# A change to a kernel

A Trainium2 kernel in raw Bass. Each change is traced through the code before it is run; then its result is given, and at the end why.

## The inputs

From the reference program:

~~~python
kernel_name = 'mk_decoder_preln_d2_seqx_r8_1ef056'
~~~

The reference program's inputs, by name, type and shape:

~~~text
x: float32 [4, 256, 128]
ctx_1024: float32 [4, 256, 128]
mask_BxS2_bk0: bool [4, 256]
L0_attn_in_proj_w: float32 [128, 772]
L0_attn_conv_w: float32 [512, 1, 4]
L0_attn_conv_b: float32 [512]
L0_attn_dt_bias: float32 [4]
L0_attn_A_log: float32 [4]
L0_attn_D: float32 [4]
L0_attn_norm_w: float32 [256]
L0_attn_out_proj_w: float32 [256, 128]
L0_xattn_ln_x_w: float32 [128]
L0_xattn_ln_x_b: float32 [128]
L0_xattn_ln_l_w: float32 [128]
L0_xattn_ln_l_b: float32 [128]
L0_xattn_Wq: float32 [128, 512]
L0_xattn_Wkv: float32 [128, 1024]
L0_xattn_q_scale: float32 [64]
L0_xattn_k_scale: float32 [64]
L0_xattn_Wo: float32 [512, 128]
L0_xattn_ln_o_w: float32 [128]
L0_xattn_ln_o_b: float32 [128]
L0_ffn_wf: float32 [128, 128]
L0_ffn_uf: float32 [128, 128]
L0_ffn_bf: float32 [128]
L0_ffn_wi: float32 [128, 128]
L0_ffn_ui: float32 [128, 128]
L0_ffn_bi: float32 [128]
L0_ffn_wc: float32 [128, 128]
L0_ffn_uc: float32 [128, 128]
L0_ffn_bc: float32 [128]
L0_ffn_wo: float32 [128, 128]
L0_ffn_uo: float32 [128, 128]
L0_ffn_bo: float32 [128]
L0_ffn_in_c: float32 [128]
L1_attn_qw: float16 [128, 128]
L1_attn_kw: float16 [128, 128]
L1_attn_vw: float16 [128, 128]
L1_attn_ow: float16 [128, 128]
L1_xattn_wq: float32 [128, 128]
L1_xattn_wk: float32 [128, 128]
L1_xattn_wv: float32 [128, 128]
L1_xattn_wo: float32 [128, 128]
L1_ffn_gate_w: float32 [16, 128]
L1_ffn_ws_in: float32 [128, 128]
L1_ffn_vs_in: float32 [128, 128]
L1_ffn_ws_out: float32 [128, 128]
L1_ffn_e_win: float32 [16, 128, 64]
L1_ffn_e_vin: float32 [16, 128, 64]
L1_ffn_e_wout: float32 [16, 64, 128]
~~~

## The kernel

This version passes the check below. Parts that the changes do not touch are left out, as marked.

~~~python
from contextlib import ExitStack
import concourse.bass as bass
from concourse import mybir
F32 = mybir.dt.float32
F16 = mybir.dt.float16
BF16 = mybir.dt.bfloat16
U8 = mybir.dt.uint8
U32 = mybir.dt.uint32
I32 = mybir.dt.int32
ALU = mybir.AluOpType
ACT = mybir.ActivationFunctionType
AX = mybir.AxisListType
P = 128
B = 4
S = 256
D = 128
NT = B * S // P
EPS = 1e-5
MH = 4
MC = 4
TAPS = 4
XH = 8
XD = 64
XC = 4
AH = 16
AD = 8
TOPC = 5
E = 16
TOPE = 4
HC = 9
PADE = E + 4
SPEC_M = [("in_w", 772), ("conv_w", 16), ("conv_b", 4), ("dt_bias", 4), ("a_log", 4), ("skip", 2), ("norm_w", 2), ("out_w", 256)]
SPEC_X = [("lnx_w", 1), ("lnx_b", 1), ("lnl_w", 1), ("lnl_b", 1), ("q_scale", 1), ("k_scale", 1), ("wq", 512), ("wkv", 1024), ("wo", 512),
          ("lno_w", 128), ("lno_b", 128), ("q_scale_row", 64), ("k_scale_row", 64)]
SPEC_F = [("wf", 128), ("uf", 128), ("wi", 128), ("ui", 128), ("wc", 128), ("uc", 128), ("wo", 128), ("uo", 128),
          ("bf", 1), ("bi", 1), ("bc", 1), ("bo", 1), ("in_c", 1)]
SPEC_A = [("qw", 128), ("kw", 128), ("vw", 128), ("ow", 128)]
SPEC_C = [("wq", 128), ("wk", 128), ("wv", 128), ("wo", 128)]
SPEC_E = [("gate", 16), ("ws_in", 128), ("vs_in", 128), ("e_win", 1024), ("e_vin", 1024), ("w_out", 1152)]
SPEC_K = [("ident", 128), ("ones", 128), ("tri", 128), ("gmask", 384), ("dft", 768), ("idft", 512), ("keep", 1), ("sixteen", 1),
          ("jmod", 8), ("bd", 128), ("permute", 128)]
SPEC_R = [("cos", 256), ("sin", 256)]
SPEC_H = [("ident", 128), ("selq1", 512), ("selq2", 512), ("selk1", 512), ("selk2", 512)]
SPEC_B = [("ident", 128), ("mask_row", 224), ("mask_col", 224), ("expand", 1024)]
def width(spec):
    return sum(n for _, n in spec)
def columns(tile, spec):
    at, out = 0, {}
    for name, n in spec:
        out[name] = tile[:, at:at + n]
        at += n
    return out
class Uses:
    def __init__(self, first):
        self.first = first
        self.number = {}
    def add(self, key):
        assert key not in self.number, key
        self.number[key] = len(self.number)
        return self.number[key]
def decoder(nc, io):
    ctx = ExitStack()
    with ctx:
        def sb(name, shape, dt=F32):
            return ctx.enter_context(nc.sbuf_tensor(name, shape, dt))[:]
        def sem(name):
            return ctx.enter_context(nc.semaphore(name))
        ps = ctx.enter_context(nc.psum_tensor("ps", [P, 8 * 512], F32))
        for_act, for_vec = Uses(0), Uses(4)
        def pbank(uses, key, n=512):
            b = uses.first + uses.number[key] % 4
            return ps[:, b * 512:b * 512 + n]
        def two_banks(uses, first, second):
            assert uses.number[second] == uses.number[first] + 1
            b = uses.first + uses.number[first] % 4
            if uses.number[first] % 4 < 3:
                return [(ps[:, b * 512:(b + 2) * 512].rearrange("p (g n) -> p g n", g=2), slice(0, 2))]
            return [(pbank(uses, key).unsqueeze(1), slice(k, k + 1)) for k, key in enumerate((first, second))]
# ... lines 79 to 81 left out
        ident = K["ident"]
# ... lines 83 to 94 left out
        XTOP = 13664
        WA = 24128
        WB = 12800
        regA, regB = sb("regA", [P, WA]), sb("regB", [P, WB])
        class Carve:
            def __init__(self, region, size, at=0):
                self.region, self.size, self.at = region, size, at
            def f32(self, n):
                a = self.region[:, self.at:self.at + n]
                self.at += n
                assert self.at <= self.size, (self.at, self.size)
                return a
            def f16(self, n):
                return self.f32(n // 2).bitcast(F16)
            def bf16(self, n):
                return self.f32(n // 2).bitcast(BF16)
# ... lines 111 to 154 left out
        A1, C1, R, KH, KB = columns(w_a, SPEC_A), columns(w_c, SPEC_C), columns(w_r, SPEC_R), columns(w_h, SPEC_H), columns(w_b, SPEC_B)
# ... lines 156 to 167 left out
        qh = a.f16(2 * 2 * 1024).rearrange("p (k s t) -> p k s t", k=2, s=2)
        qst = a.f16(2 * 4 * 1024).rearrange("p (v j t) -> p v j t", v=2, j=4)
        kst = a.f16(4 * 1024).rearrange("p (j t) -> p j t", j=4)
        sixteen = a.f32(1)
        mx = a.f32(B * 2 * 16).rearrange("p (b q j g) -> p b q j g", b=B, q=2, j=4)
        mneg = a.f16(2 * 2 * 4 * 128).rearrange("p (v q j c) -> p v q j c", v=2, q=2, j=4)
# ... lines 174 to 178 left out
        pT1 = a.f32(3 * 1536).rearrange("p (v g n) -> p v g n", v=3, g=4)
# ... lines 180 to 210 left out
        G = columns(w_e, SPEC_E)
# ... lines 212 to 218 left out
        act_full, act_free, vec_full, vec_free = sem("act_full"), sem("act_free"), sem("vec_full"), sem("vec_free")
        ln_var, ln_rstd, ln_rows, x_ready = sem("ln_var"), sem("ln_rstd"), sem("ln_rows"), sem("x_ready")
        ln6_var, ln6_rstd, ln6_rows = sem("ln6_var"), sem("ln6_rstd"), sem("ln6_rows")
        def norm_count(k, b):
            return b + 1 if k == 6 else 4 * k + b + 1
# ... lines 224 to 227 left out
        LN = {"mamba": 0, "ctx": 1, "lat": 2, "rec": 3, "attn": 4, "corr": 5, "moe": 6}
        ROW = {0: 0, 1: 1, 2: 0, 3: 1, 4: 0, 5: 1, 6: 0}
        ORDER = []
# ... lines 231 to 237 left out
        def each(step, s, b):
            return [(step, s, 2 * b), (step, s, 2 * b + 1)]
# ... lines 240 to 245 left out
        FIRST = {0: [("out", 1, 0), ("gain", 1, 0)], 2: [("latent", 1, 0)], 4: [("back", 2, 0)], 6: [("rows2", 2, 0)], 8: [("latent", 2, 0)],
                 10: [("out", 3, 0), ("gain", 3, 0)], 16: [("latent", 3, 0)]}
        LAST = {0: each("head", 0, 1), 1: [("rows2", 1, 0), ("front", 2, 0)] + each("value", 1, 0), 2: [("grow", 2, 0)] + each("turn", 0, 1) + each("sum", 0, 1),
# ... lines 249 to 274 left out
        UNIT, ROOT = {}, {}
# ... lines 276 to 280 left out
        assert [key for step, *key in ORDER if step == "sum"] == [list(key) for key in UNIT]
        aside = [urow[0][:, 4:8, :].rearrange("p t n -> p (t n)"), urow[1][:, 0:4, :].rearrange("p t n -> p (t n)")]
        late = [yg.rearrange("p c n -> p (c n)"), ysq.rearrange("p c n -> p (c n)")]
        def row_of(s, tile):
            def place(s, tile):
                return 0 if s == 2 or s == 0 and tile >= 4 else 1 if tile < 4 else 2, tile % 2
            before = [key for key in UNIT if UNIT[key] < UNIT[s, tile] and place(*key) == place(s, tile)]
            kind, v = place(s, tile)
            return (hrows[:, v, :], aside[v], late[v])[kind], before[-1] if before else None
        AORDER = [("scores", 0, 0), ("rows4", 1, 0), ("scores", 0, 1), ("scores", 1, 0), ("turn4", 1, 0), ("scores", 1, 1), ("qk", 1, 0)]
        AORDER += [("scores", 2, 0), ("corr_vo", 0, 0), ("lead", 1, 0), ("scores", 2, 1), ("qk", 1, 1), ("corr_vo", 1, 0), ("scores", 3, 0)]
        AORDER += [("av", 2, 0), ("lead", 1, 1), ("scores", 3, 1), ("av", 3, 0)]
        for n in range(4 * B + 5):
            b, i = n // 4, n % 4
            if 0 <= n - 2 < 4 * B:
                AORDER.append(("pv", (n - 2) // 4, (n - 2) % 4))
            if 0 <= n - 3 < 4 * B:
                AORDER.append(("back", (n - 3) // 4, (n - 3) % 4))
            if n >= 8 and i == 0:
                AORDER.append(("out", b - 2, 0))
            if b < B and i == 0:
                AORDER.append(("stack", b, 0))
            if b < B:
                AORDER.append(("scores", n + 4, 0))
            if n < 2:
                AORDER.append(("st", 1, n))
            if 12 <= n < 16:
                AORDER.append((("rows5", "queries", "delays", "mix")[n - 12], 0, 0))
            if b < B:
                AORDER.append(("scores", n + 4, 1))
            if n >= 4 and i == 3:
                AORDER.append(("turn", b - 1, 0))
            if 12 <= n < 19:
                AORDER.append((("turn5", "spectra", "weights", "out5", "rows6", "turn6", "logits")[n - 12], 0, 0))
        EORDER = [("rows5", 1, 0), ("up", 0, 8), ("turn5", 1, 0), ("up", 0, 0), ("queries", 1, 0), ("up", 0, 1), ("choose", 0, 0), ("spectra", 1, 0)]
        EORDER += [("up", 0, 2), ("delays", 1, 0), ("up", 0, 3), ("weights", 1, 0), ("up", 0, 4), ("choice", 0, 0), ("mix", 1, 0), ("up", 0, 5)]
        EORDER += [("out5", 1, 0), ("up", 0, 6), ("weigh", 0, 0), ("rows6", 1, 0), ("up", 0, 7)] + [("weigh", 0, c) for c in (1, 2, 3)]
        EORDER += [("turn6", 1, 0)] + [("weigh", 0, c) for c in (4, 5, 6, 7)] + [("logits", 1, 0), ("up", 1, 8), ("choose", 1, 0), ("down", 0, 0)]
        EORDER += [("up", 1, 0), ("down", 0, 1), ("up", 1, 1), ("choice", 1, 0), ("up", 1, 2)]
        EORDER += [step for c in range(3, 8) for step in (("weigh", 1, c - 3), ("up", 1, c))]
        EORDER += [("weigh", 1, c) for c in (5, 6, 7)] + [("down", 1, 2), ("down", 1, 3)]
        LORDER = AORDER + EORDER
        def rows_of(n, gp):
            return [(n // 4, n % 4, g) for g in (2 * gp, 2 * gp + 1)] if n < 4 * B else []
        def columns_of(n, gp):
            return [(n // 4 - 1, n % 4, g) for g in (2 - 2 * gp, 3 - 2 * gp)] if n >= 4 else []
        da_ready, conv_ready, w_ready, gated, ysq_ready = sem("da_ready"), sem("conv_ready"), sem("w_ready"), sem("gated"), sem("ysq_ready")
        tap_ready, qkc_ready = sem("tap_ready"), sem("qkc_ready")
        dt_abs, dt_log, ea_ready = sem("dt_abs"), sem("dt_log"), sem("ea_ready")
        decay_ready, msq_ready, rms_ready = sem("decay_ready"), sem("msq_ready"), sem("rms_ready")
        sq_ready, ssq_ready, rnk_ready, query_ready = sem("sq_ready"), sem("ssq_ready"), sem("rnk_ready"), sem("query_ready")
        mask_ready, shift_ready = sem("mask_ready"), sem("shift_ready")
        ovar_ready, orstd_ready = sem("ovar_ready"), sem("orstd_ready")
        cell_ready, gates_ready, halves_ready = sem("cell_ready"), sem("gates_ready"), sem("halves_ready")
        rope_ready, lead_ready, wa_ready, mneg_zero, mneg_ready, va1_ones = sem("rope_ready"), sem("lead_ready"), sem("wa_ready"), sem("mneg_zero"), sem("mneg_ready"), sem("va1_ones")
# ... lines 336 to 340 left out
        def _(pe):
            def act_bank(key):
                n = for_act.add(key)
                if n >= 4:
                    pe.wait_ge(act_free, n - 3)
                return pbank(for_act, key)
            def vec_bank(key):
                n = for_vec.add(key)
                if n >= 4:
                    pe.wait_ge(vec_free, n - 3)
                return pbank(for_vec, key)
            def act_has(key):
                pe.wait_ge(act_free, for_act.number[key] + 1)
            def vec_has(key):
                pe.wait_ge(vec_free, for_vec.number[key] + 1)
            def rows_turn(k, b):
                pe.wait_ge(ln6_rows if k == 6 else ln_rows, norm_count(k, b))
                t = act_bank(("uT", k, b))
                for hf in range(2):
                    last = pe.transpose(t[:, hf * P:(hf + 1) * P], urow[ROW[k]][:, 2 * b + hf, :], ident)
                last.then_inc(act_full, 1)
            def values(s, tile):
                if s == 0:
                    act_has(("uT", 1, tile // 2))
                else:
                    vec_has(("uT", 2, tile // 2))
                t = act_bank(("xv", s, tile))
                pe.matmul(t, (cnT, uT[0])[s][:, tile // 2, tile % 2 * P:(tile % 2 + 1) * P], X0["wkv"][:, 512:1024],
                          start=True, stop=True).then_inc(act_full, 1)
            def head_rows(s, tile):
                u = UNIT[s, tile]
                if s == 0:
                    act_has(("uT", 1, tile // 2))
                else:
                    vec_has(("uT", 2, tile // 2))
                t = vec_bank(("kr", u)) if s else act_bank(("kr", u))
                w = X0["wq"] if s == 2 else X0["wkv"][:, 0:512]
                pe.matmul(t, (uT[0] if s else cnT)[:, tile // 2, tile % 2 * P:(tile % 2 + 1) * P], w, start=True, stop=True)\
                  .then_inc(vec_full if s else act_full, 1)
            def head_turn(s, tile):
                u = UNIT[s, tile]
# ... lines 382 to 389 left out
                for c in range(XC):
                    last = pe.transpose(t[:, c * P:(c + 1) * P], row[:, c * P:(c + 1) * P], ident)
                last.then_inc(act_full, 1)
            def half_values(b, c, s):
                t = vec_bank(("pv", b, c, s))[:, 0:256]
                for kt in range(4):
                    of = vac[:, 2 * b + kt, :] if kt < 2 else val[:, b % 2 * 2 + kt - 2, :]
                    for g in range(4):
                        at = (4 * c + g) * XD + 32 * s
                        last = pe.matmul(t[32 * g:32 * g + 32, :], of[:, at:at + 32], pT[4 * c + g][:, kt, :],
                                         start=(kt == 0), stop=(kt == 3))
                last.then_inc(vec_full, 1)
            def corr_rows(name, b):
                t = act_bank(("cr", name, b))
                for hf in range(2):
                    src = (uT[1] if name == "q" else cT)[:, b, hf * P:(hf + 1) * P]
                    last = pe.matmul(t[:, hf * P:(hf + 1) * P], src, C1["w" + name], start=True, stop=True)
                last.then_inc(act_full, 1)
            def corr_vo(bp):
                t = act_bank(("vo", bp))
                for i in range(2):
                    for hf in range(2):
                        at = (2 * i + hf) * P
                        last = pe.matmul(t[:, at:at + P], vr[:, hf, 2 * bp + i, :], C1["wo"], start=True, stop=True)
                last.then_inc(act_full, 1)
            def spectrum(f):
                t = act_bank(("fk", f))
                for hf in range(2):
                    at = hf * 384 + f * P
                    last = pe.matmul(t, K["dft"][:, at:at + P], kr[:, hf, :, :], start=(hf == 0), stop=(hf == 1))
                last.then_inc(act_full, 1)
# ... lines 421 to 430 left out
            for kind, b, c in ORDER:
# ... lines 432 to 561 left out
                elif kind == "gates":
# ... lines 563 to 566 left out
                    for o, w in ((fi[:, 0:256], "wf"), (fi[:, 256:512], "wi"), (g[:, 0:256], "wc")):
                        last = pe.matmul(o, F[w], uT[1][:, b, :], start=False, stop=True, skip_group_check=True)
                    last.then_inc(act_full, 2)
            pe.wait_ge(cell_ready, B + 1)
            for p in range(2):
                for t in range(2):
                    last = pe.matmul(pbank(for_act, ("h", p))[:, t * 256:(t + 1) * 256], uh[:, 3, :], cell[:, 0, :], start=False, stop=True,
                                     skip_group_check=True)
                last.then_inc(act_full, 1)
            for b in range(B):
                act_has(("h", b // 2))
# ... lines 578 to 581 left out
            def queries_keys(p, k):
                act_has(("uT", 4, 2 * p + 1))
                for s, w in enumerate((wa32, wrot)):
                    t = vec_bank(("qk", p, k, s))
                    pe.matmul(t, w[:, k * P:(k + 1) * P], uT[0][:, 2 * p:2 * p + 2, :], start=True, stop=True).then_inc(vec_full, 1)
            def attn_values(b):
                t = act_bank(("av", b))
                for hf in range(2):
                    last = pe.matmul(t[:, hf * P:(hf + 1) * P], uT[0][:, b, hf * P:(hf + 1) * P], wa32[:, 256:384], start=True, stop=True)
                last.then_inc(act_full, 1)
            def spread(p, k):
                pe.wait_ge(lead_ready, 2 * p + k + 1)
                pe.wait_ge(*((rest_ready, k + 1) if p else (first_rest, k + 1)))
                by_vec = (p, k) == (0, 1)
                for j in range(4):
                    t = vec_bank(("st", p, k, j)) if by_vec else act_bank(("st", p, k, j))
                    for s in range(2):
                        sel = KH[("selq1", "selq2", "selk1", "selk2")[2 * k + s]][:, j * P:(j + 1) * P]
                        last = pe.matmul(t, sel, qh[:, k, s, p * 512:(p + 1) * 512], start=(s == 0), stop=(s == 1))
                    last.then_inc(vec_full if by_vec else act_full, 1)
            for b in range(B):
                corr_rows("v", b)
# ... lines 604 to 616 left out
            for kind, b, i in LORDER:
                p, c, pair = b, i, (2 * b, 2 * b + 1)
                n, at = 4 * b + i, b * S
                if kind == "scores":
                    first, second = rows_of(b, i), columns_of(b, i)
                    if first and b < 4 and i == 0:
                        act_has(("st", 0, 0, b))
                        vec_has(("st", 0, 1, b))
                    elif first and b == 8 and i == 0:
                        act_has(("st", 1, 1, 3))
                    if second and b % 4 == 0 and i == 0:
                        act_has(("st2", second[0][0], 1))
                    rows = [vec_bank(("row", *key)) for key in first]
                    cols = [act_bank(("col", *key)) for key in second]
                    for banks, keys, at, name in ((rows, first, P, "mask_row"), (cols, second, 0, "mask_col")):
                        for t, (bb, j, g) in zip(banks, keys):
                            r = slice(32 * g, 32 * g + 32)
                            for c in range(4):
                                pe.matmul(t[32 * c:32 * c + 32, at:at + 2 * P].rearrange("p (m k) -> p m k", m=2), KB["ident"][r, r],
                                          KB[name][r, 96 - 32 * c:224 - 32 * c].unsqueeze(1).broadcast_to([32, 2, P]),
                                          start=True, stop=False, skip_group_check=True)
# ... lines 638 to 643 left out
                    for t, (bb, j, g) in zip(rows, first):
                        r, at = slice(32 * g, 32 * g + 32), bb * S
                        pe.matmul(t[:, S:S + P], qst[r, 0, j, at:at + P], kst[r, j, at:at + P], start=False, stop=True,
                                  skip_group_check=True).then_inc(vec_full, 1)
                    for t, (bb, j, g) in zip(cols, second):
                        r, at = slice(32 * g, 32 * g + 32), bb * S
                        pe.matmul(t[:, 0:P], kst[r, j, at + P:at + S], qst[r, 1, j, at + P:at + S], start=False, stop=True,
                                  skip_group_check=True).then_inc(act_full, 1)
                elif kind == "stack":
                    pe.wait_ge(mneg_ready, b + 1)
                    for jj in range(2):
                        t = act_bank(("st2", b, jj)).rearrange("p (j q) -> p j q", j=2)
                        for j in (2 * jj, 2 * jj + 1):
                            o = t[:, j % 2, :]
                            pe.matmul(o, KH["selq1"][:, j * P:(j + 1) * P], qh[:, 0, 0, at:at + S], start=True, stop=False, skip_group_check=True)
                            pe.matmul(o, KH["selq2"][:, j * P:(j + 1) * P], qh[:, 0, 1, at:at + S], start=False, stop=False, skip_group_check=True)
                            for qt in range(2):
                                last = pe.matmul(o[:, qt * P:(qt + 1) * P], mneg[:, b % 2, qt, j, :], KH["ident"], start=False, stop=True,
                                                 skip_group_check=True)
                        last.then_inc(act_full, 1)
                elif kind == "pv":
                    act_has(("col", b, i, 1))
                    if n == 0:
                        pe.wait_ge(va1_ones, 1)
                    t = act_bank(("apv", b, i))
                    for g in range(4):
                        o, h, prob = t[32 * g:32 * g + 32, 0:S], 4 * i + g, pT1[:, n % 3, g, :]
                        pe.matmul(o, va1[:, 2 * b, h, :], prob[:, P:3 * P], start=True, stop=False)
                        last = pe.matmul(o[:, P:S], va1[:, 2 * b + 1, h, :], prob[:, 0:P], start=False, stop=True)
                    last.then_inc(act_full, 1)
                elif kind == "back":
                    act_has(("apv", b, i))
# ... lines 676 to 679 left out
                elif kind == "turn":
                    vec_has(("aback", b, 3))
                    t = act_bank(("oT1", b))
                    for qt in range(2):
                        last = pe.transpose(t[:, qt * P:(qt + 1) * P], or1[:, b % 2, qt, :], ident)
                    last.then_inc(act_full, 1)
                elif kind == "out":
                    act_has(("oT1", b))
# ... lines 688 to 724 left out
                elif kind == "mix":
                    pe.wait_ge(mbd_ready, p + 1)
                    t = act_bank(("mix", p))
                    for b in pair:
                        last = pe.matmul(t[:, b % 2 * P:(b % 2 + 1) * P], mbd[:, b, :, :].rearrange("p h j -> p (h j)"), K["permute"],
                                         start=True, stop=True)
                    last.then_inc(act_full, 1)
                elif kind == "out5":
                    act_has(("mix", p))
# ... lines 734 to 740 left out
                elif kind == "logits":
# ... lines 742 to 745 left out
                    for tile in range(4):
                        last = pe.matmul(t[:, tile * E:(tile + 1) * E], uT[0][:, 2 * p + tile // 2, tile % 2 * P:(tile % 2 + 1) * P],
                                         G["gate"], start=True, stop=True)
                    last.then_inc(act_full, 1)
                elif kind == "up":
                    w1, w3 = (G["e_win"][:, c * P:(c + 1) * P], G["e_vin"][:, c * P:(c + 1) * P]) if c < 8 else (G["ws_in"], G["vs_in"])
# ... lines 752 to 764 left out
                        last = pe.transpose(t[0:48, tile * P:(tile + 1) * P], comb3[:, 4 * p + tile, :, :].rearrange("p s e -> p (s e)"), KB["ident"])
# ... lines 766 to 776 left out
        def _(act):
            steps = 0
            def after(ins):
                nonlocal steps
                steps += 1
                ins.then_inc(act_step, 1)
                act.wait_ge(act_step, steps)
            def full(key):
                act.wait_ge(act_full, for_act.number[key] + 1)
            def vec_bank_full(key):
                act.wait_ge(vec_full, for_vec.number[key] + 1)
            def vec_bank_read(key):
                act.wait_ge(vec_free, for_vec.number[key] + 1)
            def copy_out(key, dst, src, scale=1.0):
                full(key)
                act.activation(dst, src, ACT.Copy, scale=scale).then_inc(act_free, 1)
            def copy_uT(k, b):
                copy_out(("uT", k, b), uT[ROW[k]][:, b, :], pbank(for_act, ("uT", k, b), S))
            def values(s, tile):
                key = ("xv", s, tile)
                full(key)
                act.activation(val[:, tile % 4, :] if s else vac[:, tile, :], pbank(for_act, key), ACT.Copy,
                               scale=maskf[:, tile:tile + 1] if s == 0 else 1.0).then_inc(act_free, 1)
# ... lines 800 to 813 left out
            def head_turned(s, tile):
                u = UNIT[s, tile]
                at = (tile % 4 if s else tile) * P
                if s == 2 and tile == 0:
                    act.wait_ge(qkc_ready, 1)
                copy_out(("kT", u), (kc, kl, qT)[s][:, :, at:at + P], pbank(for_act, ("kT", u)).rearrange("p (c t) -> p c t", c=XC),
                         scale=qkc[:, 0:1] if s == 2 else 1.0)
            def corr_rows(name, b):
                copy_out(("cr", name, b), {"q": qr, "k": kr, "v": vr}[name][:, :, b, :],
                         pbank(for_act, ("cr", name, b), 256).rearrange("p (h n) -> p h n", h=2))
            def corr_vo(bp):
                copy_out(("vo", bp), vo[:, 2 * bp:2 * bp + 2, :], pbank(for_act, ("vo", bp)).rearrange("p (b n) -> p b n", b=2))
            def spectrum(f):
                copy_out(("fk", f), pr[:, f, :], pbank(for_act, ("fk", f)))
            def attn_values(b):
                copy_out(("av", b), va1[:, 2 * b:2 * b + 2, :, 0:AD], pbank(for_act, ("av", b), 256).rearrange("p (t h d) -> p t h d", t=2, h=AH))
            def lead(p, k):
                act.wait_ge(rope_ready, 2 * p + k + 1)
                act.activation(qh[:, k, 0, p * 512:(p + 1) * 512], rot[:, k, 0, :], ACT.Copy).then_inc(lead_ready, 1)
            def spread(p, k):
                for j in range(4):
                    key = ("st", p, k, j)
                    if k == 0:
                        copy_out(key, qst[:, 0, j, p * 512:(p + 1) * 512], pbank(for_act, key))
                    else:
                        full(key)
                        act.activation(kst[:, j, p * 512:(p + 1) * 512], pbank(for_act, key), ACT.Identity, bias=K["sixteen"]).then_inc(act_free, 1)
# ... lines 841 to 847 left out
            for kind, b, c in ORDER:
                h = c
                if kind == "in" and c >= 2:
                    key, k = ("in", b, c), c - 2
                    vec_bank_full(key)
                    act.activation(xc[:, k, b * 512:(b + 1) * 512], pbank(for_vec, key), ACT.Identity, bias=M["conv_b"][:, k:k + 1],
                                   scale=M["conv_w"][:, 4 * k + 3:4 * k + 4]).then_inc(tap_ready, 1)
                elif kind == "silu":
                    vec_bank_read(("in", b, c))
# ... lines 857 to 875 left out
                elif kind == "grow":
                    vec_bank_read(("bc", b, 1))
                    act.activation(eL[:, b % 2, :, :], eL[:, b % 2, :, :], ACT.Exp).then_inc(decay_ready, 1)
                elif kind == "back":
                    act.wait_ge(gated, b + 1)
# ... lines 881 to 908 left out
                elif kind == "gates":
# ... lines 910 to 915 left out
                    act.activation(gat[:, b % 2, 0, :], fi[:, 0:256], ACT.Tanh, bias=halfb[:, 0:1], scale=0.5)
                    act.activation(gat[:, b % 2, 1, :], fi[:, 256:512], ACT.Tanh, bias=halfb[:, 1:2], scale=0.5).then_inc(act_free, 1)
                    act.activation(gat[:, b % 2, 2, :], pbank(for_act, ("g", b), 256), ACT.Tanh, bias=F["bc"]).then_inc(act_free, 1)
            for p in range(2):
# ... lines 920 to 929 left out
            lead(0, 1)
            for b in range(2):
                attn_values(b)
            spread(0, 0)
            used = []
            for kind, b, i in LORDER:
                p, c, pair = b, i, (2 * b, 2 * b + 1)
                n = 4 * b + i
                if kind == "stack":
                    for jj in range(2):
                        copy_out(("st2", b, jj), qst[:, 1, 2 * jj:2 * jj + 2, b * S:(b + 1) * S],
                                 pbank(for_act, ("st2", b, jj)).rearrange("p (j q) -> p j q", j=2))
                elif kind == "scores" and columns_of(b, i):
                    first, second = [("col", *key) for key in columns_of(b, i)]
                    full(second)
                    for scores, of in two_banks(for_act, first, second):
                        g = first[3] + of.start
                        act.activation(pT1[:, (b - 4) % 3, g:g + of.stop - of.start, :], scores[:, :, 0:3 * P], ACT.Exp, scale=1.0 / 11.3125)\
                           .then_inc(act_free, of.stop - of.start)
                elif kind == "pv":
                    if n >= 2:
                        vec_bank_full(("aback", (n - 2) // 4, (n - 2) % 4))
                    copy_out(("apv", b, i), oc1[:, n % 2, :], pbank(for_act, ("apv", b, i), 256))
                elif kind == "turn":
                    if b >= 2:
                        vec_bank_full(("out4", b - 2))
                    copy_out(("oT1", b), oT1[:, b % 2, :], pbank(for_act, ("oT1", b), 256))
# ... lines 957 to 970 left out
                elif kind == "weights":
                    act.wait_ge(corr_diff, p + 1)
                    act.activation(tope[:, 2 * p:2 * p + 2, 0:TOPC], delta[:, 2 * p:2 * p + 2, 0:TOPC], ACT.Exp).then_inc(corr_exp, 1)
                elif kind == "mix":
                    full(("mix", p))
# ... lines 976 to 981 left out
                elif kind == "logits":
                    full(("gl", p))
                    act.activation(gex[:, 4 * p:4 * p + 4, :], pbank(for_act, ("gl", p), 4 * E).rearrange("p (t e) -> p t e", t=4), ACT.Exp,
                                   scale=-1.0).then_inc(act_free, 1)
                elif kind == "up":
                    key = ("hin", p, c)
# ... lines 988 to 993 left out
        def _(vec):
            steps = 0
            def after(ins):
                nonlocal steps
                steps += 1
                ins.then_inc(vec_step, 1)
                vec.wait_ge(vec_step, steps)
            def full(key):
                vec.wait_ge(vec_full, for_vec.number[key] + 1)
            def own(key):
                vec.wait_ge(vec_free, for_vec.number[key] + 1)
            def act_read(key):
                vec.wait_ge(act_free, for_act.number[key] + 1)
            def var(k, b, src):
                vec.bn_stats(stats[:, k, 2 * b, :], src[:, 2 * b, :])
                after(vec.bn_stats(stats[:, k, 2 * b + 1, :], src[:, 2 * b + 1, :]))
                vec.bn_aggr(mv[:, k, 2 * b, :], stats[:, k, 2 * b, :])
                vec.bn_aggr(mv[:, k, 2 * b + 1, :], stats[:, k, 2 * b + 1, :]).then_inc(ln6_var if k == 6 else ln_var, 1)
            def rows(k, b, src):
                vec.wait_ge(ln6_rstd if k == 6 else ln_rstd, norm_count(k, b))
                for t in (2 * b, 2 * b + 1):
                    last = vec.tensor_scalar(urow[ROW[k]][:, t, :], src[:, t, :], mv[:, k, t, 0:1], rstd[:, k, t:t + 1],
                                             ALU.subtract, ALU.mult)
                last.then_inc(ln6_rows if k == 6 else ln_rows, 1)
            def residual(key, b):
                full(key)
                xb = x[:, 2 * b:2 * b + 2, :]
                vec.tensor_tensor(xb, xb, pbank(for_vec, key, 256).rearrange("p (t n) -> p t n", t=2), ALU.add).then_inc(vec_free, 1)
                own(key)
# ... lines 1023 to 1045 left out
            def rows_read(s, tile):
                vec.wait_ge(sq_ready, UNIT[s, tile] + 1)
                vec.wait_ge(act_full, for_act.number[("kT", UNIT[s, tile])] + 1)
            def head_copy(s, tile):
                u = UNIT[s, tile]
                row, before = row_of(s, tile)
                full(("kr", u))
                if before:
                    rows_read(*before)
                vec.tensor_copy(row, pbank(for_vec, ("kr", u))).then_inc(vec_free, 1)
            def head_sum(s, tile):
                u = UNIT[s, tile]
                vec.wait_ge(sq_ready, u + 1)
                vec.tensor_reduce(ssq[:, s, tile, :], squares[u % 2].rearrange("p (h d) -> p h d", h=XH), AX.X, ALU.add).then_inc(ssq_ready, 1)
            def shares(b, c, s):
                key = ("pv", b, c, s)
                full(key)
                if b >= 1:
                    full(("out1", b - 1))
                vec.tensor_tensor(oT[:, c, s, :], pbank(for_vec, key, 256), rec, ALU.mult).then_inc(vec_free, 1)
            def query_norm(tile):
                u = UNIT[2, tile]
                vec.wait_ge(rnk_ready, ROOT[2, tile] + 1)
                row = row_of(2, tile)[0].rearrange("p (h d) -> p h d", h=XH)
                vec.tensor_tensor(row, row, rnk[:, 2, tile, :].unsqueeze(2).broadcast_to([P, XH, XD]), ALU.mult).then_inc(query_ready, 1)
# ... lines 1071 to 1221 left out
            def turn_products(p, k):
                for s, table in enumerate((R["cos"], R["sin"])):
                    key = ("qk", p, k, s)
                    full(key)
                    vec.tensor_tensor(rot[:, k, s, :].rearrange("p (b t) -> p b t", b=2), pbank(for_vec, key).rearrange("p (b t) -> p b t", b=2),
                                      table.unsqueeze(1).broadcast_to([P, 2, S]), ALU.mult).then_inc(vec_free, 1)
            def turn_sum(p, k):
                own(("qk", p, k, 1))
                vec.tensor_tensor(rot[:, k, 0, :], rot[:, k, 0, :], rot[:, k, 1, :], ALU.add).then_inc(rope_ready, 1)
            def rest(k):
                vec.wait_ge(lead_ready, k + 1)
                vec.tensor_tensor(qh[:, k, 1, 0:512], rot[:, k, 0, :], qh[:, k, 0, 0:512], ALU.subtract).then_inc(first_rest, 1)
            for b in range(2):
                residual(("hrow", b), b)
# ... lines 1236 to 1249 left out
            for j in range(4):
                full(("st", 0, 1, j))
                vec.tensor_scalar(kst[:, j, 0:512], pbank(for_vec, ("st", 0, 1, j)), K["sixteen"], None, ALU.add).then_inc(vec_free, 1)
            vec.wait_ge(mneg_zero, 1)
            ups = 0
            for kind, b, i in LORDER:
                p, c, pair = b, i, (2 * b, 2 * b + 1)
                two, tiles = slice(2 * p, 2 * p + 2), slice(4 * p, 4 * p + 4)
                n = 4 * b + i
                if kind == "scores" and rows_of(b, i):
                    first, second = [("row", *key) for key in rows_of(b, i)]
                    full(second)
                    gp, (_, b, i, g) = i, first
                    for scores, of in two_banks(for_vec, first, second):
                        heads = slice(g + of.start, g + of.stop)
                        vec.tensor_reduce(mx[:, b, 1, i, heads], scores[:, :, 0:S], AX.X, ALU.max)
                        vec.tensor_reduce(mx[:, b, 0, i, heads], scores[:, :, S:S + P], AX.X, ALU.max).then_inc(vec_free, of.stop - of.start)
                    if i == 3 and gp == 1:
                        own(second)
                        if b >= 2:
                            vec.wait_ge(act_full, for_act.number[("st2", b - 2, 1)] + 1)
                        for q in range(2):
                            last = vec.tensor_scalar(mneg[:, b % 2, q, :, 24::32], mx[:, b, q, :, :], -1.0 / 16, None, ALU.mult)
                        last.then_inc(mneg_ready, 1)
                elif kind == "back":
                    key = ("aback", b, i)
                    full(key)
                    t = pbank(for_vec, key, 256).rearrange("p (q j n) -> p q j n", q=2, j=4)
                    d = rec1[:, b, :, 4 * i:4 * i + 4].unsqueeze(3)
                    after(vec.reciprocal(d, t[:, :, :, AD:AD + 1]))
                    o = or1[:, b % 2, :, 32 * i:32 * i + 32].rearrange("p q (g d) -> p q g d", g=4)
                    vec.tensor_tensor(o, t[:, :, :, 0:AD], d.broadcast_to([P, 2, 4, AD]), ALU.mult).then_inc(vec_free, 1)
                elif kind == "out":
# ... lines 1283 to 1373 left out
        def _(pool):
            steps = 0
            def after(ins):
                nonlocal steps
                steps += 1
                ins.then_inc(pool_step, 1)
                pool.wait_ge(pool_step, steps)
            def root(dst, tmp, src, n, eps, done):
                after(pool.tensor_scalar(tmp, src, eps, None, ALU.add))
                pool.tensor_tensor(dst, tmp, half[:, 0:n], ALU.pow).then_inc(done, 1)
            def norm_root(k, b):
                pool.wait_ge(ln6_var if k == 6 else ln_var, norm_count(k, b))
                root(rstd[:, k, 2 * b:2 * b + 2], rtmp[:, k, 2 * b:2 * b + 2], mv[:, k, 2 * b:2 * b + 2, 1], 2, EPS, ln6_rstd if k == 6 else ln_rstd)
            def head_root(s, tile):
                u = UNIT[s, tile]
                pool.wait_ge(ssq_ready, u + 1)
                if s == 2:
                    after(pool.tensor_scalar(ssq[:, s, tile, :], ssq[:, s, tile, :], 1e-24, None, ALU.max))
                else:
                    after(pool.tensor_scalar(ssq[:, s, tile, :], ssq[:, s, tile, :], 1e-24, 1.0 / 64, ALU.max, ALU.mult))
                pool.tensor_tensor(rnk[:, s, tile, :], ssq[:, s, tile, :], half[:, 0:XH], ALU.pow).then_inc(rnk_ready, 1)
# ... lines 1395 to 1419 left out
                    root(ort[:, 1, 2 * b:2 * b + 2], ort[:, 0, 2 * b:2 * b + 2], omv[:, 2 * b:2 * b + 2, 1], 2, EPS, orstd_ready)
                    norm_root(3, b)
            for b in range(B):
                norm_root(4, b)
            for kind, b, i in LORDER:
                if kind == "lead":
                    pool.wait_ge(lead_ready, 3 + i)
                    pool.tensor_tensor(qh[:, i, 1, 512:1024], rot[:, i, 0, :], qh[:, i, 0, 512:1024], ALU.subtract).then_inc(rest_ready, 1)
                elif kind == "out":
                    if b == 0:
                        after(pool.memset(place, 0.0))
                        pool.sem_inc(place_zero, 1)
                        after(pool.memset(gpad[:, :, E:PADE], -1.0))
                        after(pool.memset(gfind[:, :, TOPE:8], -1.0))
                        pool.sem_inc(gpad_set, 1)
                    norm_root(5, b)
                elif kind == "out5":
                    norm_root(6, 2 * b)
                    norm_root(6, 2 * b + 1)
        @block.sync
        def _(sp):
            for dst, src, done in ((x, "x", x_in), (w_k, "k", k_in), (w_m, "m", m_in), (cx, "ctx", c_in), (w_x, "xw", xw_in),
                                   (mask8, "mask", mask_in), (w_f, "f", f_in)):
                sp.dma_start(dst[:], io[src]).then_inc(done, 16)
            sp.wait_ge(ln_var, 4 * 2 + B)
            for dst, src, done in ((w_c, "c", c1_in), (w_a, "a", a_in), (w_r, "r", r_in), (w_h, "h", h_in), (w_b, "b", b_in)):
                sp.dma_start(dst, io[src]).then_inc(done, 16)
            sp.wait_ge(vec_full, for_vec.number[("out1", B - 1)] + 1)
            sp.dma_start(w_e, io["e"]).then_inc(e_in, 16)
            for b in range(B):
# ... lines 1450 to 1452 left out
def program(nc, arrays):
    io = {}
    for name, a in arrays.items():
        io[name] = nc.dram_tensor("in_" + name, a.shape, mybir.dt.from_np(a.dtype), kind="ExternalInput").ap()
    for name in ("x", "ctx"):
        io[name] = io[name].rearrange("b (h p) d -> p (b h) d", p=P)
    out = nc.dram_tensor("out_rows", (B, S, D), F32, kind="ExternalOutput").ap()
    io["out"] = out.rearrange("b (h p) d -> p (b h) d", p=P)
    decoder(nc, io)
def kernel(**inputs):
# ... lines 1463 to 1467 left out
    def pack(spec, parts):
        cols = []
        for name, n in spec:
            a = parts[name]
            assert a.size in (P * n, n), (name, a.shape)
            cols.append(a.reshape(P, n) if a.size == P * n else np.broadcast_to(a.reshape(1, n), (P, n)))
        return np.ascontiguousarray(np.concatenate(cols, axis=1))
    def chunks(a):
        return a.reshape(-1, P, a.shape[1]).transpose(1, 0, 2)
    def col(a):
        return a.reshape(-1, P).T
# ... lines 1479 to 1484 left out
    cross = pack(SPEC_X, {
        "lnx_w": w[m + "ln_x_w"].reshape(P, 1), "lnx_b": w[m + "ln_x_b"].reshape(P, 1), "lnl_w": w[m + "ln_l_w"].reshape(P, 1),
        "lnl_b": w[m + "ln_l_b"].reshape(P, 1), "q_scale": np.tile(w[m + "q_scale"], 2).reshape(P, 1), "k_scale": np.tile(w[m + "k_scale"], 2).reshape(P, 1),
# ... lines 1488 to 1514 left out
    freq = np.tile(np.repeat(freq, 2, axis=0), (AH, 1))
# ... lines 1516 to 1546 left out
~~~

## The check

Each version is built for the chip and then run in the instruction-level simulator with its race detector on. The run must end, and the outputs must be finite and agree with the reference within bounds. A version can fail by a data race, a semaphore race, a deadlock, NaN or inf, wrong values, a read of memory that it has not written, or a refusal by the build. The simulator fills memory that was never written with NaN and refuses most reads of bytes that still belong to an earlier tile.

## Change 1, to the kernel above

~~~diff
--- before.py
+++ after.py
@@ -287,27 +287,29 @@
             before = [key for key in UNIT if UNIT[key] < UNIT[s, tile] and place(*key) == place(s, tile)]
             kind, v = place(s, tile)
             return (hrows[:, v, :], aside[v], late[v])[kind], before[-1] if before else None
-        AORDER = [("scores", 0, 0), ("rows4", 1, 0), ("scores", 0, 1), ("scores", 1, 0), ("turn4", 1, 0), ("scores", 1, 1), ("qk", 1, 0)]
-        AORDER += [("scores", 2, 0), ("corr_vo", 0, 0), ("lead", 1, 0), ("scores", 2, 1), ("qk", 1, 1), ("corr_vo", 1, 0), ("scores", 3, 0)]
-        AORDER += [("av", 2, 0), ("lead", 1, 1), ("scores", 3, 1), ("av", 3, 0)]
+        LAG = 3
+        AORDER = [("scores", 0, 0), ("rows4", 1, 0), ("scores", 0, 1), ("turn4", 1, 0), ("scores", 1, 0), ("corr_vo", 0, 0), ("scores", 1, 1)]
+        AORDER += [("scores", 2, 0), ("qk", 1, 0), ("stack", 0, 0), ("scores", 2, 1), ("corr_vo", 1, 0)]
         for n in range(4 * B + 5):
-            b, i = n // 4, n % 4
+            u, b, i = n + LAG, n // 4, n % 4
             if 0 <= n - 2 < 4 * B:
                 AORDER.append(("pv", (n - 2) // 4, (n - 2) % 4))
             if 0 <= n - 3 < 4 * B:
                 AORDER.append(("back", (n - 3) // 4, (n - 3) % 4))
             if n >= 8 and i == 0:
                 AORDER.append(("out", b - 2, 0))
-            if b < B and i == 0:
-                AORDER.append(("stack", b, 0))
-            if b < B:
-                AORDER.append(("scores", n + 4, 0))
-            if n < 2:
-                AORDER.append(("st", 1, n))
+            if u < 4 * B + LAG:
+                AORDER.append(("scores", u, 0))
+            if n < 4:
+                AORDER.append((("lead", 1, 0), ("lead", 1, 1), ("st", 1, 0), ("st", 1, 1))[n])
             if 12 <= n < 16:
                 AORDER.append((("rows5", "queries", "delays", "mix")[n - 12], 0, 0))
-            if b < B:
-                AORDER.append(("scores", n + 4, 1))
+            if u % 2 == 0 and 4 <= u <= 4 * B:
+                AORDER.append(("stack", (u - 2) // 4, (u - 2) % 4 // 2))
+            if u < 4 * B + LAG:
+                AORDER.append(("scores", u, 1))
+            if n < 3:
+                AORDER.append((("qk", 1, 1), ("av", 2, 0), ("av", 3, 0))[n])
             if n >= 4 and i == 3:
                 AORDER.append(("turn", b - 1, 0))
             if 12 <= n < 19:
@@ -323,7 +325,8 @@
         def rows_of(n, gp):
             return [(n // 4, n % 4, g) for g in (2 * gp, 2 * gp + 1)] if n < 4 * B else []
         def columns_of(n, gp):
-            return [(n // 4 - 1, n % 4, g) for g in (2 - 2 * gp, 3 - 2 * gp)] if n >= 4 else []
+            n -= LAG
+            return [(n // 4, n % 4, g) for g in (2 - 2 * gp, 3 - 2 * gp)] if n >= 0 else []
         da_ready, conv_ready, w_ready, gated, ysq_ready = sem("da_ready"), sem("conv_ready"), sem("w_ready"), sem("gated"), sem("ysq_ready")
         tap_ready, qkc_ready = sem("tap_ready"), sem("qkc_ready")
         dt_abs, dt_log, ea_ready = sem("dt_abs"), sem("dt_log"), sem("ea_ready")
@@ -624,8 +627,8 @@
                         vec_has(("st", 0, 1, b))
                     elif first and b == 8 and i == 0:
                         act_has(("st", 1, 1, 3))
-                    if second and b % 4 == 0 and i == 0:
-                        act_has(("st2", second[0][0], 1))
+                    if second and second[0][1] % 2 == 0 and i == 0:
+                        act_has(("st2", second[0][0], second[0][1] // 2))
                     rows = [vec_bank(("row", *key)) for key in first]
                     cols = [act_bank(("col", *key)) for key in second]
                     for banks, keys, at, name in ((rows, first, P, "mask_row"), (cols, second, 0, "mask_col")):
@@ -650,17 +653,18 @@
                         pe.matmul(t[:, 0:P], kst[r, j, at + P:at + S], qst[r, 1, j, at + P:at + S], start=False, stop=True,
                                   skip_group_check=True).then_inc(act_full, 1)
                 elif kind == "stack":
-                    pe.wait_ge(mneg_ready, b + 1)
-                    for jj in range(2):
-                        t = act_bank(("st2", b, jj)).rearrange("p (j q) -> p j q", j=2)
-                        for j in (2 * jj, 2 * jj + 1):
-                            o = t[:, j % 2, :]
-                            pe.matmul(o, KH["selq1"][:, j * P:(j + 1) * P], qh[:, 0, 0, at:at + S], start=True, stop=False, skip_group_check=True)
-                            pe.matmul(o, KH["selq2"][:, j * P:(j + 1) * P], qh[:, 0, 1, at:at + S], start=False, stop=False, skip_group_check=True)
-                            for qt in range(2):
-                                last = pe.matmul(o[:, qt * P:(qt + 1) * P], mneg[:, b % 2, qt, j, :], KH["ident"], start=False, stop=True,
-                                                 skip_group_check=True)
-                        last.then_inc(act_full, 1)
+                    t = act_bank(("st2", b, i)).rearrange("p (j q) -> p j q", j=2)
+                    for j in (2 * i, 2 * i + 1):
+                        o = t[:, j % 2, :]
+                        pe.matmul(o, KH["selq1"][:, j * P:(j + 1) * P], qh[:, 0, 0, at:at + S], start=True, stop=False, skip_group_check=True)
+                        pe.matmul(o, KH["selq2"][:, j * P:(j + 1) * P], qh[:, 0, 1, at:at + S], start=False, stop=False, skip_group_check=True)
+                    pe.wait_ge(mneg_ready, 2 * b + i + 1)
+                    for j in (2 * i, 2 * i + 1):
+                        o = t[:, j % 2, :]
+                        for qt in range(2):
+                            last = pe.matmul(o[:, qt * P:(qt + 1) * P], mneg[:, b % 2, qt, j, :], KH["ident"], start=False, stop=True,
+                                             skip_group_check=True)
+                    last.then_inc(act_full, 1)
                 elif kind == "pv":
                     act_has(("col", b, i, 1))
                     if n == 0:
@@ -936,15 +940,14 @@
                 p, c, pair = b, i, (2 * b, 2 * b + 1)
                 n = 4 * b + i
                 if kind == "stack":
-                    for jj in range(2):
-                        copy_out(("st2", b, jj), qst[:, 1, 2 * jj:2 * jj + 2, b * S:(b + 1) * S],
-                                 pbank(for_act, ("st2", b, jj)).rearrange("p (j q) -> p j q", j=2))
+                    copy_out(("st2", b, i), qst[:, 1, 2 * i:2 * i + 2, b * S:(b + 1) * S],
+                             pbank(for_act, ("st2", b, i)).rearrange("p (j q) -> p j q", j=2))
                 elif kind == "scores" and columns_of(b, i):
                     first, second = [("col", *key) for key in columns_of(b, i)]
                     full(second)
                     for scores, of in two_banks(for_act, first, second):
                         g = first[3] + of.start
-                        act.activation(pT1[:, (b - 4) % 3, g:g + of.stop - of.start, :], scores[:, :, 0:3 * P], ACT.Exp, scale=1.0 / 11.3125)\
+                        act.activation(pT1[:, (b - LAG) % 3, g:g + of.stop - of.start, :], scores[:, :, 0:3 * P], ACT.Exp, scale=1.0 / 11.3125)\
                            .then_inc(act_free, of.stop - of.start)
                 elif kind == "pv":
                     if n >= 2:
@@ -1264,13 +1267,12 @@
                         heads = slice(g + of.start, g + of.stop)
                         vec.tensor_reduce(mx[:, b, 1, i, heads], scores[:, :, 0:S], AX.X, ALU.max)
                         vec.tensor_reduce(mx[:, b, 0, i, heads], scores[:, :, S:S + P], AX.X, ALU.max).then_inc(vec_free, of.stop - of.start)
-                    if i == 3 and gp == 1:
+                    if i % 2 == 1 and gp == 1:
                         own(second)
                         if b >= 2:
-                            vec.wait_ge(act_full, for_act.number[("st2", b - 2, 1)] + 1)
-                        for q in range(2):
-                            last = vec.tensor_scalar(mneg[:, b % 2, q, :, 24::32], mx[:, b, q, :, :], -1.0 / 16, None, ALU.mult)
-                        last.then_inc(mneg_ready, 1)
+                            vec.wait_ge(act_full, for_act.number[("st2", b - 2, i // 2)] + 1)
+                        vec.tensor_scalar(mneg[:, b % 2, :, i - 1:i + 1, 24::32], mx[:, b, :, i - 1:i + 1, :], -1.0 / 16, None, ALU.mult)\
+                           .then_inc(mneg_ready, 1)
                 elif kind == "back":
                     key = ("aback", b, i)
                     full(key)
@@ -1426,13 +1428,13 @@
                     pool.wait_ge(lead_ready, 3 + i)
                     pool.tensor_tensor(qh[:, i, 1, 512:1024], rot[:, i, 0, :], qh[:, i, 0, 512:1024], ALU.subtract).then_inc(rest_ready, 1)
                 elif kind == "out":
+                    norm_root(5, b)
                     if b == 0:
                         after(pool.memset(place, 0.0))
                         pool.sem_inc(place_zero, 1)
                         after(pool.memset(gpad[:, :, E:PADE], -1.0))
                         after(pool.memset(gfind[:, :, TOPE:8], -1.0))
                         pool.sem_inc(gpad_set, 1)
-                    norm_root(5, b)
                 elif kind == "out5":
                     norm_root(6, 2 * b)
                     norm_root(6, 2 * b + 1)
~~~

### Trace

1. The diff, in order.
   - AORDER is rebuilt with `LAG = 3`: `stack` becomes two steps per batch, and `turn4`, `qk`, `lead`, `st`, `av` and `corr_vo` move.
   - `columns_of` subtracts LAG.
   - The PE column gate becomes `act_has(("st2", bb, j // 2))`.
   - PE `stack` takes one bank per step, issues both j's q products, then waits on `mneg_ready` at `2 * b + i + 1`, then adds the `mneg` products.
   - ACT copies one `st2` bank per step, and its pT1 slot is `(b - LAG) % 3`.
   - Vector writes `mneg` per pair of j.
   - Pool calls `norm_root(5, b)` before its memsets.

2. Order by hand.
   - The lead-in ends with scores(2,0), qk(1,0), stack(0,0), scores(2,1), corr_vo(1,0).
   - n=0, u=3: scores(3,0), lead(1,0), scores(3,1), qk(1,1).
   - n=1, u=4: scores(4,0), lead(1,1), stack(0,1), scores(4,1), av 2.
   - n=3, u=6: st(1,1), then stack(1,0).
   - n=13, u=16: stack(14//4, 14%4//2) = stack(3,1).
   - All eight stacks occur once. Columns run u=3 to 18, giving (0,0) to (3,3), so all sixteen occur.

3. Is each column fed by its stack? Column (0,0) at u=3 follows stack(0,0), (0,2) at u=5 follows stack(0,1) at u=4, and (1,0) at u=7 follows stack(1,0) at u=6. `act_has(("st2", second[0][0], second[0][1] // 2))` waits for ACT's copy, and its key is already numbered. Odd j reuses the wait made for j-1. Closed.

4. Does `mneg_ready` deadlock or come early? Vector increments after rows j=1 and j=3 of each batch, at scores(1,1), (3,1), (5,1), ..., (15,1), reaching 8. Stack(0,0) wants 1 after scores(1,1), stack(0,1) wants 2 after scores(3,1), and stack(3,1) wants 8 at u=16, after u=15. Each producer precedes its consumer in the shared order.

5. The `mneg` write.
   - The destination `[:, b % 2, :, i-1:i+1, 24::32]` is [128,2,2,4] and the `mx` source is [128,2,2,4]. Both have three free dimensions, as in the reads of `back`.
   - `own(second)` orders the reductions before the read.
   - For b=2, i=1 the wait on `act_full` of st2(0,0) covers PE's last read of that half. Closed.

6. pT1 has three slots. At loop n, ACT's exp for column n writes slot n%3, last read by pv(n-3). ACT has already copied apv(n-2), which needed `act_full` of that pv, and matmuls complete in program order, as the Trainium skill's TensorE page states. Closed. PE's pv waits on `("col", b, i, 1)`, the last released column of that step, so the read is ordered too.

7. Moved steps.
   - qk(1,0) precedes lead(1,0), and qk(1,1) precedes lead(1,1), so `rope_ready` reaches 3 and 4 in order.
   - st(1,0) at n=2 waits on `lead_ready` 3 and `rest_ready` 1, before stack(2,0) at n=7 reads the second half of `qh`.
   - st(1,1) at n=3 precedes scores(8,0), gated by `act_has(("st", 1, 1, 3))`.
   - av 2 and av 3 precede pv(2,0) at n=10.
   - corr_vo(0) reads `vr`; the PE already waited on st(0,0,1), numbered after the `cr` v keys.
   - Pool's memsets now follow `norm_root(5, 0)`, whose `ln_var` count of 21 Vector should supply; those Vector `out` lines are left out.

8. PE `stack` against the PSUM bits. The tile is `act_bank(("st2", b, i))`, 512 fp32 columns, one 2 KiB bank, viewed as two halves of 256. Both j of a pair share this bank over all 128 partitions. The new issue order for stack(0,0) is:
   - j=0: selq1 into columns 0–255 with `start=True`, then selq2 with `start=False`;
   - j=1: selq1 into columns 256–511 with `start=True`, then selq2 with `start=False`;
   - the wait, then j=0: `mneg` into 0–127 and 128–255 with `start=False`;
   - j=1: `mneg` into 256–383 and 384–511 with `start=False`.

9. Does the second `start=True` touch the first half? The Trainium skill's PSUM page says that a first matmul clears the written bits of the whole 2 KiB bank on every quadrant written, whichever bytes it writes, and that a second open group's start makes the first group's next matmul overwrite its partial sum. So j=1's start clears the bits of columns 0–255 while their data stay. The `mneg` matmuls of j=0 find clear bits and replace the q values. For j=1 the bits of 256–511 are set, and the addition is right.

10. Was the old order exposed to this? It finished both `mneg` products of j=0 before j=1's `start=True`. After that nothing accumulated into 0–255, and the data survived. The hoist of the q products above the wait creates the overlap. `skip_group_check=True` stands on these matmuls and asks that the groups not be checked, so a refusal is not expected.

11. Consequence. ACT copies the bank to `qst[:, 1, 2*i:2*i+2, ...]`. For j=0 and j=2 in every batch, that holds only `-max/16` at the columns 24::32 and zeros elsewhere, with no q. The printed column product `kst[r, j, at + P:at + S]` against `qst[r, 1, j, at + P:at + S]` then yields the same score for every key of a query, before the mask. The exponentials are finite, and pv sums them with the ones column. Half the heads therefore get an unweighted mean of their allowed values. No byte is unwritten, and no unordered access arises from this, since all of it is one engine's queue.

12. Could the error stay within the bounds? Scores are divided by 11.3125, so the softmax may be fairly flat, which shrinks the deviation. Still, eight of sixteen heads lose their query, and later top-5 delay and expert choices depend on the result. The bounds are not printed, which leaves a small chance.

13. Weighing. The order, the semaphore counts, the pT1 slots and the `mneg` reuse close. The one fault is certain on every schedule: j=1's start in the shared `st2` bank clears j=0's written bits before its `mneg` accumulation. The forecast is a run that ends with finite but wrong values.

Verdict before the run: it gives wrong values (chance of passing: 8 in 100).

### Result

The version produced NaN or inf.

~~~text
NonfiniteError: regA has 112 nonfinite elements, 1.3671875%
~~~

## Trying a fix

Step 9 found the fault. The 8192 elements behind 112 and 1.3671875% match one `back`'s broadcast read of `d`; 112 is 14 query-head rows of `AD` values. Likely their unshifted exponentials underflow, so the reciprocal of a zero sum makes NaN. One start per bank cures it.

~~~diff
--- before.py
+++ after.py
@@ -657,5 +657,5 @@
                     for j in (2 * i, 2 * i + 1):
                         o = t[:, j % 2, :]
-                        pe.matmul(o, KH["selq1"][:, j * P:(j + 1) * P], qh[:, 0, 0, at:at + S], start=True, stop=False, skip_group_check=True)
+                        pe.matmul(o, KH["selq1"][:, j * P:(j + 1) * P], qh[:, 0, 0, at:at + S], start=(j == 2 * i), stop=False, skip_group_check=True)
                         pe.matmul(o, KH["selq2"][:, j * P:(j + 1) * P], qh[:, 0, 1, at:at + S], start=False, stop=False, skip_group_check=True)
                     pe.wait_ge(mneg_ready, 2 * b + i + 1)
~~~

The even j's start clears the whole bank once. The odd j's `selq1` product then overwrites columns whose bits are clear, and `selq2` and both `mneg` products accumulate in both halves. The hoist above the wait stays, and no semaphore count or bank number changes. The remaining risk is a second fault in the moved steps or in Vector lines left out, which the NaN may have hidden; the trace found those orders closed, so a pass is likely. Chance of passing: 87 in 100.

The patched version passed the check.

The run confirms that one start per bank lets this input pass; the patched version was not run on a chip. The patch cures the fault and gives up nothing of the change: the q products stay ahead of the `mneg_ready` wait. Placing `rec1`, of which `d` is a view, in regA rests on left-out lines, and the underflow on values that are not printed. The word "unshifted" before the patch is wrong: the shift by the maximum remained, and the q products were lost. A zero sum would give an infinite reciprocal, and its product with a zero numerator a NaN; the count of 112 in 8192 fits the broadcast read of `d` as well as the output. The printed lines show no other place to mend.

## Why change 1 failed

The deciding rule is the Trainium skill's on PSUM: a start clears the written bits of the whole 2 KiB bank in the quadrants written, not the data. Before the change, even j's `mneg` products were finished before odd j's `start=True`, so nothing was left to accumulate into the cleared half. A chip would be harmed too, since the skill gives the clearing as measured on trn2.

The trace in hindsight. Steps 8 to 10 reach the real cause. Step 11 went wrong with the unweighted mean. It took equal scores per query to give a plain mean, which holds only while the common shift stays in range, and it did not ask how large the shift was. It also puts `-max/16` at columns 24::32 of what ACT copies: `mneg` is the stationary operand, so its columns 24::32 become partitions 24::32 of the bank and of `qst`.

The printed `ACT.Exp, scale=1.0 / 11.3125` shows no other protection: the subtraction of the maximum was meant to cancel against q·k, and without q it stands alone. In fp32 a maximum of about -1000 overflows the exponential, and one somewhat above 1000 takes it to zero. `vec.reciprocal(d, t[:, :, :, AD:AD + 1])` adds nothing to the denominator. That risk was readable before the run. Whether this input reaches such sizes is not printed, so NaN or inf could not be forecast over wrong values with certainty.

Step 12 weighs only how far the values deviate, and step 13 inherits the finite values. The findings on order, semaphores and pT1 agree with the pass of the patched version.

To carry over. When matmuls of two groups that share a PSUM bank and a 32-partition quadrant are reordered, check that no second start there comes between a group's start and its last accumulation. If the lost term balances a subtracted softmax maximum, follow the uncancelled shift through the exponential and the reciprocal before forecasting finite values.
